# A change to a kernel

A Trainium2 kernel in raw Bass. Each change is traced through the code before it is run; then its result is given, and at the end why.

## The inputs

From the reference program:

~~~python
kernel_name = 'mk_adj_resnorm_d4_adj_r2_033fe9'
~~~

The reference program's inputs, by name, type and shape:

~~~text
x: float32 [4096, 128]
adj: float32 [4096, 4096]
L0_gnn_v_node_feats: float32 [4096, 128]
L0_gnn_uv_W1: float32 [128, 128]
L0_gnn_uv_b1: float32 [128]
L0_gnn_uv_W2: float32 [128, 128]
L0_gnn_uv_b2: float32 [128]
L0_gnn_uv_W3: float32 [128, 128]
L0_gnn_uv_b3: float32 [128]
L0_gnn_vu_W1: float32 [128, 128]
L0_gnn_vu_b1: float32 [128]
L0_gnn_vu_W2: float32 [128, 128]
L0_gnn_vu_b2: float32 [128]
L0_gnn_vu_W3: float32 [128, 128]
L0_gnn_vu_b3: float32 [128]
L1_gnn_W: float32 [128, 128]
L1_gnn_b: float32 [128]
L2_gnn_W: float32 [128, 128]
L2_gnn_b: float32 [128]
~~~

## The kernel

This version passes the check below. Parts that the changes do not touch are left out, as marked.

~~~python
from contextlib import ExitStack
from collections import namedtuple
import concourse.bass as bass
from concourse import mybir
NODES, FEATURES = 4096, 128
P = 128
BLOCK = 512
BLOCKS = NODES // BLOCK
HALF = BLOCKS // 2
TILES = BLOCK // P
NODE_TILES = NODES // P
GRANULE_TILES = 2
GRANULE = GRANULE_TILES * BLOCK
GRANULES_PER_BLOCK = TILES // GRANULE_TILES
RAW_SLOTS = 4
SPLIT_SLOTS = 4
LEAD = 3
ADJ_T = NODES // (TILES * BLOCK)
ADJ = ADJ_T + BLOCKS * BLOCKS
LN_EPS = 1e-5
LEAK = 0.01
# ... lines 22 to 38 stand in the diff
    Group(5, 1, 3, -1, (0, 1, 2, 3), (7, 6, 5, 4), (), False),
    Group(6, 0, 0, +1, (3, 2, 1, 0), (), (), True),
    Group(6, 1, 4, +1, (0, 1, 2, 3, 4, 5, 6, 7), (), (), False),
    Group(7, 0, 7, -1, (0, 1, 2, 3, 4, 5, 6, 7), (), (), False),
    Group(7, 1, 3, -1, (0, 1, 2, 3, 4, 5, 6, 7), (), (), False),
]
def blocks_of(group):
    return group.own + group.shared
def granules_of(group):
# ... lines 48 to 103 stand in the diff
    ds = bass.ds
    ctx = ExitStack()
    with ctx:
        def sb(name, shape, dt=f32):
            return ctx.enter_context(nc.sbuf_tensor(name, shape, dt))
        def bank_pair(name):
            return ctx.enter_context(nc.psum_tensor(name, [P, 2 * BLOCK], f32))
        def bank(name):
            return ctx.enter_context(nc.psum_tensor(name, [P, BLOCK], f32))
        def sem(name):
            return ctx.enter_context(nc.semaphore(name))
        raw = sb("raw", [P, RAW_SLOTS, TILES * BLOCK])
        mat_hi = sb("mat_hi", [P, SPLIT_SLOTS, GRANULE], f32r)
        mat_lo = sb("mat_lo", [P, SPLIT_SLOTS, GRANULE], f32r)
        u_hi = [sb(f"u_hi{k}", [P, NODES], f32r) for k in range(2)]
        u_lo = [sb(f"u_lo{k}", [P, NODES], f32r) for k in range(2)]
# ... lines 120 to 131 stand in the diff
        moments = sb("moments", [P, TILES, 2])
        wait_carrier = sb("wait_carrier", [P, 1])
        var_eps = sb("var_eps", [P, TILES])
        root = sb("root", [P, TILES])
        inv_root = sb("inv_root", [P, TILES])
        newton = sb("newton", [P, TILES])
        better_root = sb("better_root", [P, TILES])
        rstd = sb("rstd", [P, TILES])
        scale_out = sb("scale_out", [P, TILES])
        scale_in = sb("scale_in", [P, TILES])
# ... lines 142 to 150 left out
        conv1_scale = sb("conv1_scale", [P, NODE_TILES])
        conv2_scale = sb("conv2_scale", [P, NODE_TILES])
        col_sum = sb("col_sum", [P, NODE_TILES])
        col_zero = sb("col_zero", [P, NODE_TILES])
        col_safe = sb("col_safe", [P, NODE_TILES])
        col_inv = sb("col_inv", [P, NODE_TILES])
        col_not = sb("col_not", [P, NODE_TILES])
# ... lines 158 to 164 stand in the diff
        acc = bank_pair("acc")
        part = bank_pair("part")
        dense = [bank("dense0"), bank("dense1")]
        natural = bank("natural")
        projected = bank("projected")
        raw_loaded = [sem(f"raw_loaded{k}") for k in range(RAW_SLOTS)]
        x_loaded = [sem(f"x_loaded{k}") for k in range(BLOCKS)]
        constants_loaded = sem("constants_loaded")
        ones_set = sem("ones_set")
        hi_done = sem("hi_done")
        lo_done = sem("lo_done")
        granule_used = sem("granule_used")
        row_added = sem("row_added")
        evacuated = sem("evacuated")
        part_free = sem("part_free")
        dense_done = [sem(f"dense_done{k}") for k in range(3)]
        pre_ready = [sem(f"pre_ready{k}") for k in range(3)]
        act_ready = [sem(f"act_ready{k}") for k in range(3)]
# ... lines 183 to 189 stand in the diff
        normed = sem("normed")
        turned_done = sem("turned_done")
        turned_ready = sem("turned_ready")
        project_done = sem("project_done")
        saved = sem("saved")
        vector_step = sem("vector_step")
        degree_step = sem("degree_step")
        x_hi_ready = sem("x_hi_ready")
        x_split = sem("x_split")
        degree_summed = sem("degree_summed")
        degree_safe_ready = sem("degree_safe_ready")
        degree_root_ready = sem("degree_root_ready")
        degrees_ready = sem("degrees_ready")
        out_stored = sem("out_stored")
        def cols(block):
            return ds(block * BLOCK, BLOCK)
        def tile(t):
            return slice(t * P, (t + 1) * P)
        def bank_of(pair, n):
            return pair[:, ds((n & 1) * BLOCK, BLOCK)]
        def part_turn(turn):
            return before(turn.group, lambda g: 1 if g.shared else 0) + turn.i
        def partial_cols(turn):
            low = HALF if max(turn.group.first_out, turn.group.first_out + turn.group.step) >= HALF else 0
# ... lines 214 to 225 stand in the diff
                        sp.wait_ge(lo_done, GRANULES_PER_BLOCK * (number - RAW_SLOTS + 1))
                    sp.dma_start(raw[:, slot, :],
                                 stream[ds(turn.out * BLOCKS + (first + jb), 1), :, :].rearrange("o p n -> (o p) n"))\
                      .then_inc(raw_loaded[slot], 16)
            run_turns(sp, turn_loads)
        @block.gpsimd
        def _(pool):
            nc.gpsimd.memset(ones[:], 1.0).then_inc(ones_set, 1)
            pool.wait_ge(ones_set, 1)
            nc.gpsimd.memset(row_sums[:], 0.0).then_inc(row_added, 1)
            nc.gpsimd.memset(normed_n[:, 0:1], 0.0).then_inc(saved, 1)
            for sweep in range(KINDS.index(MLP_LAST), len(KINDS)):
                group = GROUPS[2 * sweep]
# ... lines 239 to 244 stand in the diff
                    else:
                        pool.dma_start(out[ds(out_block, 1), :, :].rearrange("o p n -> (o p) n"),
                                       normed_n[:]).then_inc(out_stored, 16)
                        pool.wait_ge(out_stored, 16 * (i + 1))
                        nc.gpsimd.tensor_tensor(pool_scratch[:], ones[:], ones[:], ALU.add).then_inc(saved, 1)
# ... lines 250 to 265 stand in the diff
                slot = block_place % RAW_SLOTS
                if k % GRANULES_PER_BLOCK == 0:
                    act.wait_ge(raw_loaded[slot], 16 * (turn_block_round(turn) + block_place // RAW_SLOTS + 1))
                if not (isinstance(number, int) and number < SPLIT_SLOTS):
                    act.wait_ge(granule_used, number - SPLIT_SLOTS + 1)
                start = (k % GRANULES_PER_BLOCK) * GRANULE
                if not is_counted(turn, k):
                    nc.scalar.activation(mat_hi[:, k % SPLIT_SLOTS, :], raw[:, slot, start:start + GRANULE],
                                         ACT.Copy).then_inc(hi_done, 1)
                    return
                for t in range(GRANULE_TILES):
                    jt = blocks_of(turn.group)[block_place] * TILES + (k % GRANULES_PER_BLOCK) * GRANULE_TILES + t
                    done = nc.scalar.activation(
                        mat_hi[:, k % SPLIT_SLOTS, t * BLOCK:(t + 1) * BLOCK],
                        raw[:, slot, start + t * BLOCK:start + (t + 1) * BLOCK], ACT.Copy,
                        accum_out=col_sums[:, jt, ds(turn.out, 1)])
                done.then_inc(hi_done, 1)
# ... lines 283 to 313 stand in the diff
                elif step == "turned":
# ... lines 315 to 344 stand in the diff
                                         ACT.Copy).then_inc(part_free, 1)
# ... lines 346 to 352 stand in the diff
                                            x_res[:, c * BLOCK:(c + 1) * BLOCK], ACT.Copy)
                done.then_inc(x_hi_ready, 1)
            split_x(0)
            for k in range(LEAD):
                granule(first, k)
# ... lines 358 to 368 stand in the diff
            def granule(turn, k):
                number = turn.granule0 + k
                slot = (k // GRANULES_PER_BLOCK) % RAW_SLOTS
                start = (k % GRANULES_PER_BLOCK) * GRANULE
                dve.wait_ge(hi_done, number + 1)
                if is_counted(turn, k):
                    g = turn.group
                    adds_before = (before(g, lambda q: len(q.counted) * TILES)
                                   + turn.i * len(g.counted) * TILES
                                   + sorted(g.counted).index(k // GRANULES_PER_BLOCK) * TILES
                                   + (k % GRANULES_PER_BLOCK) * GRANULE_TILES)
                    for t in range(GRANULE_TILES):
                        dve.wait_ge(row_added, adds_before + t + 1)
                        nc.vector.tensor_tensor(row_sums[:, cols(turn.out)], row_sums[:, cols(turn.out)],
                                                raw[:, slot, start + t * BLOCK:start + (t + 1) * BLOCK],
                                                ALU.add).then_inc(row_added, 1)
# ... lines 385 to 400 stand in the diff
                    nc.vector.scalar_tensor_tensor(act_t[:], pre_t[:], LEAK, pre_t[:], ALU.mult,
                                                   ALU.max).then_inc(act_ready[k], 1)
                elif step == "moments":
                    dve.wait_ge(natural_done, e + 1)
                    x_here = x_res[:, cols(where)]
                    if kind != MLP_LAST:
                        dve.wait_ge(saved, norm_tail + 1)
# ... lines 408 to 440 stand in the diff
                        signalled(nc.vector.bn_aggr(moments[:, c, :], stats[:, c, :]))
                    wait_own()
                    nc.vector.tensor_scalar(var_eps[:], moments[:, :, 1], LN_EPS, None,
                                            ALU.add).then_inc(var_ready, 1)
                elif step == "norm":
                    dve.wait_ge(root_ready, norm_tail + 1)
                    signalled(nc.vector.reciprocal(inv_root[:], root[:]))
                    wait_own()
                    signalled(nc.vector.scalar_tensor_tensor(newton[:], var_eps[:], 0.5, inv_root[:],
                                                             ALU.mult, ALU.mult))
                    wait_own()
                    signalled(nc.vector.scalar_tensor_tensor(better_root[:], root[:], 0.5, newton[:],
# ... lines 453 to 464 stand in the diff
                    assert count[0] == VECTOR_STEPS[kind], (kind, count[0])
# ... lines 466 to 482 stand in the diff
                    steps[0] += 1
                    instruction.then_inc(degree_step, 1)
                    dve.wait_ge(degree_step, steps[0])
                dve.wait_ge(degree_summed, 1)
                chained(nc.vector.tensor_scalar(degree[:], projected[:, 0:NODE_TILES], 1.0, None, ALU.add))
                chained(nc.vector.tensor_scalar(is_zero[:], degree[:], 0.0, None, ALU.is_equal))
                nc.vector.tensor_tensor(degree_safe[:], degree[:], is_zero[:], ALU.add)\
# ... lines 490 to 499 left out
                chained(nc.vector.scalar_tensor_tensor(degree_work[:], degree_safe[:], 0.5, degree_inv[:],
                                                       ALU.mult, ALU.mult))
                chained(nc.vector.scalar_tensor_tensor(degree_better[:], degree_root[:], 0.5, degree_work[:],
                                                       ALU.mult, ALU.add))
                chained(nc.vector.tensor_tensor(root_or_zero[:], degree_better[:], not_zero[:], ALU.mult))
                chained(nc.vector.reciprocal(conv2_scale[:], root_or_zero[:]))
                chained(nc.vector.reciprocal(degree_inv[:], degree_better[:]))
# ... lines 507 to 529 stand in the diff
                nc.vector.tensor_tensor(u_lo[0][:, here], x_res[:, here], u_hi[0][:, here].bitcast(f32),
                                        ALU.subtract).then_inc(x_split, 1)
                if c == BLOCKS - 1:
                    dve.wait_ge(x_split, BLOCKS)
                    nc.vector.memset(inv_root[:], 0.0).then_inc(u_ready, 1)
            split_x(0)
            for k in range(LEAD):
                granule(first, k)
                split_x(k + 1)
            for c in range(LEAD + 1, BLOCKS):
# ... lines 540 to 572 stand in the diff
                    done.then_inc(natural_done, 1)
                elif step == "turn_x":
                    pe.wait_ge(normed, norm_tail + 1)
                    for c in range(TILES):
                        done = nc.tensor.transpose(dense[1][:, tile(c)], normed_n[:, tile(c)], ident[:])
                    done.then_inc(turned_done, 1)
                elif step == "project":
# ... lines 580 to 585 stand in the diff
                    done.then_inc(project_done, 1)
            def sum_degrees():
                counted = sum(HALF * TILES * len(g.counted) for g in GROUPS)
                assert counted == BLOCKS * NODE_TILES
                pe.wait_ge(row_added, counted + 1)
                pe.wait_ge(ones_set, 1)
                for t in range(NODE_TILES):
                    done = nc.tensor.matmul(projected[:, t:t + 1], row_sums[:, tile(t)], ones[:],
                                            start=True, stop=True)
# ... lines 595 to 601 stand in the diff
                    if turn.fresh:
                        pe.wait_ge(u_ready, n)
                if group.shared:
                    pe.wait_ge(part_free, part_turn(turn) + 1)
                acc_out, part_out = bank_of(acc, n), bank_of(part, n)
                last_own, last_shared = len(group.own) - 1, len(blocks_of(group)) - 1
                for k in range(turn.granules):
                    place = k // GRANULES_PER_BLOCK
                    jb, shared = blocks_of(group)[place], place > last_own
                    if k % GRANULES_PER_BLOCK == 0:
                        if isinstance(n, int) and n == 0:
                            pe.wait_ge(x_split, place + 1)
                        elif (turn.fresh and place == last_own) or (group.shared and place == last_shared):
                            pe.wait_ge(u_ready, n + 1)
                    pe.wait_ge(lo_done, turn.granule0 + k + 1)
                    for target, parity in ((acc_out, here), (part_out, there))[:1 + shared]:
                        first_place = len(group.own) if target is part_out else 0
                        for t in range(GRANULE_TILES):
                            jt = jb * TILES + (k % GRANULES_PER_BLOCK) * GRANULE_TILES + t
                            start = place == first_place and k % GRANULES_PER_BLOCK == 0 and t == 0
                            stop = k == turn.granules - 1 and t == GRANULE_TILES - 1
                            strip = slice(t * BLOCK, (t + 1) * BLOCK)
                            hi, lo = mat_hi[:, k % SPLIT_SLOTS, strip], mat_lo[:, k % SPLIT_SLOTS, strip]
                            nc.tensor.matmul(target, u_hi[parity][:, tile(jt)], hi, start=start, stop=False)
                            nc.tensor.matmul(target, u_hi[parity][:, tile(jt)], lo, start=False, stop=False)
# ... lines 627 to 640 stand in the diff
    import numpy as np
    import concourse.bacc as bacc
    from concourse.bass_utils import run_bass_kernel_spmd
    a, x = np.asarray(adj), np.asarray(x)
    strip = (-1, P, TILES * BLOCK)
    arrays = {
        "stream": np.concatenate([
            x.reshape(ADJ_T, -1, P, FEATURES).transpose(0, 2, 1, 3).reshape(strip),
# ... lines 649 to 666 left out
~~~

## The check

Each version is built for the chip and then run in the instruction-level simulator with its race detector on. The run must end, and the outputs must be finite and agree with the reference within bounds. A version can fail by a data race, a semaphore race, a deadlock, NaN or inf, wrong values, a read of memory that it has not written, or a refusal by the build. The simulator fills memory that was never written with NaN and refuses most reads of bytes that still belong to an earlier tile. The race detector takes semaphore waits and drains, with what follows from them, as order. Queue order serves between TensorE's matmuls and transposes, except in the row-tile case below; on another engine it does not order a compute instruction's write after an earlier compute instruction's read, whatever the distance. It also counts as data races, when nothing orders them, two engines on one PSUM bank and 32-partition quadrant, reads included; two matmuls from different row tiles of one tiling mode into one bank and quadrant; and two Pool instructions in which different Q7 cores both read or both write the same 16 partitions, the cores being counted from each operand's start partition. A wait on an engine's compute instruction covers its earlier compute instructions. Most reads of SBUF or PSUM bytes last written under another tensor's name are refused, padding included.

## Change 1, to the kernel above

~~~diff
--- before.py
+++ after.py
@@ -22,17 +22,18 @@
 MLP_U, MLP_LAST, CONV_1, CONV_2, HYPER = range(5)
 KINDS = [MLP_U, MLP_U, MLP_U, MLP_U, MLP_LAST, CONV_1, CONV_2, HYPER]
 FIRST_NORMED = BLOCKS * KINDS.index(MLP_LAST)
+FIRST_SCALED = BLOCKS * KINDS.index(CONV_1)
 DEGREE_TURN = FIRST_NORMED
 Group = namedtuple("Group", "sweep second first_out step own shared counted adds_partial")
 GROUPS = [
     Group(0, 0, 0, +1, (0, 1, 2, 3, 4, 5, 6, 7), (), (), False),
-    Group(0, 1, 4, +1, (4, 5, 6, 7), (0, 1, 2, 3), (6, 7), False),
+    Group(0, 1, 4, +1, (4, 5, 6, 7), (0, 1, 2, 3), (2, 3, 6, 7), False),
     Group(1, 0, 7, -1, (4, 5, 6, 7), (), (), True),
-    Group(1, 1, 3, -1, (0, 1, 2, 3), (7, 6, 5, 4), (4, 5, 6, 7), False),
-    Group(2, 0, 0, +1, (3, 2, 1, 0), (), (2, 3), True),
+    Group(1, 1, 3, -1, (0, 1, 2, 3), (7, 6, 5, 4), (2, 3, 4, 5), False),
+    Group(2, 0, 0, +1, (3, 2, 1, 0), (), (), True),
     Group(2, 1, 4, +1, (6, 7, 4, 5), (0, 1, 2, 3), (2, 3, 4, 5), False),
-    Group(3, 0, 7, -1, (4, 5, 6, 7), (), (2, 3), True),
-    Group(3, 1, 3, -1, (0, 1, 2, 3), (7, 6, 5, 4), (2, 3), False),
+    Group(3, 0, 7, -1, (4, 5, 6, 7), (), (), True),
+    Group(3, 1, 3, -1, (2, 3, 0, 1), (7, 6, 5, 4), (2, 3, 6, 7), False),
     Group(4, 0, 0, +1, (3, 2, 1, 0), (), (), True),
     Group(4, 1, 4, +1, (4, 5, 6, 7), (0, 1, 2, 3), (), False),
     Group(5, 0, 7, -1, (4, 5, 6, 7), (), (), True),
@@ -48,56 +49,89 @@
     return GRANULES_PER_BLOCK * len(blocks_of(group))
 def before(group, count):
     return sum(HALF * count(g) for g in GROUPS[:GROUPS.index(group)])
-Turn = namedtuple("Turn", "group i n out tail tail_out kind fresh last granules granule0 block0")
-def turn_of(group, i, fresh=False, last=False):
-    n = BLOCKS * group.sweep + HALF * group.second + i
+Turn = namedtuple("Turn", "group i n out tails fresh last granules granule0 block0")
+Tail = namedtuple("Tail", "kind n out sweep stage")
+ALL, FIRST, SECOND = range(3)
+LONG_TAILS = (MLP_LAST, CONV_1)
+def turn_of(group, i, last=False):
+    sweep, per_turn = group.sweep, granules_of(group)
+    fresh = isinstance(i, int) and i == 0 and not group.second
+    first_of_group = isinstance(i, int) and i == 0
+    n = BLOCKS * sweep + HALF * group.second + i
     out = group.first_out + group.step * i
-    kind = None if fresh and group.sweep == 0 else KINDS[group.sweep - 1 if fresh else group.sweep]
-    return Turn(group, i, n, out, n - 1, out if fresh else out - group.step, kind, fresh, last,
-                granules_of(group), before(group, granules_of) + i * granules_of(group),
+    tails = []
+    if fresh:
+        if sweep:
+            tails.append(Tail(KINDS[sweep - 1], n - 1, out, sweep - 1, ALL))
+    else:
+        kind = KINDS[sweep]
+        split = kind in LONG_TAILS
+        second_turn = isinstance(i, int) and i == 1 and not group.second
+        if split and not second_turn and (not group.second or first_of_group):
+            tails.append(Tail(kind, n - 2, out - 2 * group.step, sweep, SECOND))
+        tails.append(Tail(kind, n - 1, out - group.step, sweep, FIRST if split and not group.second else ALL))
+    return Turn(group, i, n, out, tails, fresh, last, per_turn,
+                before(group, granules_of) + i * per_turn,
                 before(group, lambda g: len(blocks_of(g))) + i * len(blocks_of(group)))
 def run_turns(eng, body):
     for group in GROUPS:
+        split = KINDS[group.sweep] in LONG_TAILS
         at_end = group is GROUPS[-1]
-        if not group.second:
-            body(turn_of(group, 0, fresh=True))
-        with eng.Fori(0 if group.second else 1, HALF - 1 if at_end else HALF) as i:
+        start = (int(split) if group.second else 1 + split)
+        for i in range(start):
+            body(turn_of(group, i))
+        with eng.Fori(start, HALF - 1 if at_end else HALF) as i:
             body(turn_of(group, i))
         if at_end:
             body(turn_of(group, HALF - 1, last=True))
-def tensor_places(turn):
-    if turn.kind == MLP_U:
+def tensor_places(turn, tail):
+    if tail.kind == MLP_U:
         return {"dense1": 0, "dense2": 2, "dense3": 4, "natural": 5 if turn.fresh else 6}
-    if turn.kind == MLP_LAST:
+    if tail.kind == MLP_LAST:
         start = {"dense1": 0, "dense2": 2, "dense3": 4}
+        if tail.stage == SECOND:
+            return {"turn_x": 5, "project": 6}
+        if tail.stage == FIRST:
+            return start | {"natural": 7}
         if turn.fresh:
             return start | {"natural": 5, "turn_x": 5, "project": 5}
-        if turn.granules == 8:
-            return start | {"natural": 6, "turn_x": 7, "project": 7}
-        return start | {"natural": 6, "turn_x": 10, "project": 11}
-    if turn.kind == CONV_1:
-        return {"natural": 0} | ({"turn_x": 4, "project": 5} if turn.fresh else {"turn_x": 5, "project": 6})
+        return start | {"natural": 7, "turn_x": 10, "project": 11}
+    if tail.kind == CONV_1:
+        if tail.stage == SECOND:
+            return {"turn_x": 0, "project": 2}
+        if tail.stage == FIRST:
+            return {"natural": 1}
+        return {"natural": 1} | ({"turn_x": 4, "project": 5} if turn.fresh else {"turn_x": 9, "project": 11})
     return {"natural": 0}
-def split_places(turn):
-    end = turn.granules + LEAD
-    if turn.kind == MLP_U:
+def split_places(turn, tail):
+    if tail.kind == MLP_U:
         return {"leaky1": 5, "leaky2": 7, "leaky3": 9, "operand": 10 if turn.fresh else 11}
-    if turn.kind == MLP_LAST:
-        start = {"scales": 3, "leaky1": 5, "leaky2": 7, "leaky3": 9}
-        if turn.granules == 8:
-            at = 10 if turn.fresh else end
-            return start | {"moments": at, "root": at, "norm": at, "turned": at, "operand": at}
-        return start | {"moments": 11, "root": 11, "norm": 12, "turned": 13, "operand": 14}
-    if turn.kind == CONV_1:
-        start = {"scales": 3, "moments": 4, "norm": 5, "root": 6}
-        return start | ({"turned": 9, "operand": 10} if turn.fresh else {"turned": 10, "operand": 11})
-    if turn.kind == CONV_2:
-        return {"scales": 3, "moments": 4, "norm": 5, "root": 6, "operand": 8}
-    return {"scales": 3, "moments": 4, "norm": 5, "root": 6}
-VECTOR_STEPS = {MLP_U: 0, MLP_LAST: 12, CONV_1: 18, CONV_2: 18, HYPER: 15}
-def vector_steps_before(kind, tail):
-    first = BLOCKS * KINDS.index(kind)
-    return sum(BLOCKS * VECTOR_STEPS[k] for k in KINDS[:KINDS.index(kind)]) + (tail - first) * VECTOR_STEPS[kind]
+    if tail.kind == MLP_LAST:
+        start = {"leaky1": 4, "leaky2": 7, "leaky3": 9}
+        if tail.stage == SECOND:
+            return {"scale_in": 4, "moments": 4, "root": 6, "norm": 6, "turned": 10, "operand": 11}
+        if tail.stage == FIRST:
+            return start
+        if turn.fresh:
+            return start | {"scale_in": 4, "moments": 10, "root": 10, "norm": 10, "turned": 10, "operand": 10}
+        return start | {"scale_in": 12, "moments": 12, "root": 12, "norm": 12, "turned": 14, "operand": 15}
+    if tail.kind == CONV_1:
+        if tail.stage == SECOND:
+            return {"scale_in": 3, "turned": 4, "operand": 6}
+        if tail.stage == FIRST:
+            return {"scale_out": 3, "moments": 5, "root": 7, "norm": 8}
+        if turn.fresh:
+            return {"scale_out": 3, "scale_in": 3, "moments": 4, "root": 6, "norm": 5, "turned": 9, "operand": 10}
+        return {"scale_out": 3, "moments": 5, "root": 8, "norm": 8, "scale_in": 9, "turned": 13, "operand": 15}
+    if tail.kind == CONV_2:
+        return {"scale_out": 3, "moments": 4, "root": 6, "norm": 6, "operand": 8}
+    return {"scale_out": 3, "moments": 4, "root": 6, "norm": 6}
+def steps_at(turn, places, order, k):
+    return [(tail, step) for tail in turn.tails for step in order if places(turn, tail).get(step) == k]
+VECTOR_STEPS = {MLP_U: 0, MLP_LAST: 12, CONV_1: 16, CONV_2: 17, HYPER: 15}
+def vector_steps_before(tail):
+    kinds = KINDS[:tail.sweep]
+    return sum(BLOCKS * VECTOR_STEPS[k] for k in kinds) + (tail.n - BLOCKS * tail.sweep) * VECTOR_STEPS[tail.kind]
 def gnn_stack(nc, stream, weights, mlp_biases, conv_biases, identity, out):
     f32, f32r = mybir.dt.float32, mybir.dt.float32r
     ALU, ACT, AX = mybir.AluOpType, mybir.ActivationFunctionType, mybir.AxisListType
@@ -120,12 +154,14 @@
         partial = sb("partial", [P, HALF * BLOCK])
         x_res = sb("x_res", [P, NODES])
         row_sums = sb("row_sums", [P, NODES])
+        u_own = row_sums
         col_sums = sb("col_sums", [P, NODE_TILES, BLOCKS])
         out_t = sb("out_t", [P, BLOCK])
         pre_t = sb("pre_t", [P, BLOCK])
         act_t = sb("act_t", [P, BLOCK])
         sum_n = sb("sum_n", [P, BLOCK])
         conv_n = sb("conv_n", [P, BLOCK])
+        x_bias = sb("x_bias", [P, BLOCK])
         normed_n = sb("normed_n", [P, BLOCK])
         normed_t = sb("normed_t", [P, BLOCK])
         stats = sb("stats", [P, TILES, 6])
@@ -158,7 +194,7 @@
         hyper_scale = sb("hyper_scale", [P, NODE_TILES])
         w = sb("w", [P, 8, FEATURES])
         b_mlp = sb("b_mlp", [P, 6])
-        b_conv = sb("b_conv", [P, 2, FEATURES])
+        b_conv = sb("b_conv", [P, TILES + 1, FEATURES])
         ident = sb("ident", [P, P])
         ones = sb("ones", [P, 1])
         pool_scratch = sb("pool_scratch", [P, 1])
@@ -183,7 +219,10 @@
         natural_done = sem("natural_done")
         u_hi_ready = sem("u_hi_ready")
         u_ready = sem("u_ready")
-        scales_ready = sem("scales_ready")
+        scale_out_ready = sem("scale_out_ready")
+        scale_in_ready = sem("scale_in_ready")
+        u_own_ready = sem("u_own_ready")
+        x_bias_ready = sem("x_bias_ready")
         var_ready = sem("var_ready")
         root_ready = sem("root_ready")
         rstd_ready = sem("rstd_ready")
@@ -214,12 +253,19 @@
             return cols(turn.out - low)
         def is_counted(turn, k):
             return k < turn.granules and k // GRANULES_PER_BLOCK in turn.group.counted
+        CONSTANTS = 16 * (3 + TILES + 1)
         block = ctx.enter_context(nc.Block())
         @block.sync
         def _(sp):
+            def load_x(c):
+                sp.dma_start(x_res[:, c * BLOCK:(c + 1) * BLOCK],
+                             stream[c // TILES, :, (c % TILES) * BLOCK:(c % TILES + 1) * BLOCK])\
+                  .then_inc(x_loaded[c], 16)
             def turn_loads(turn):
                 first = ADJ if turn.group.sweep == len(KINDS) - 1 else ADJ_T
                 for place, jb in enumerate(blocks_of(turn.group)):
+                    if turn.fresh and turn.group.sweep == 0:
+                        load_x(place)
                     number = turn.block0 + place
                     slot = place % RAW_SLOTS
                     if not (isinstance(number, int) and number < RAW_SLOTS):
@@ -239,6 +285,12 @@
                 with pool.Fori(0, BLOCKS) as i:
                     tail = BLOCKS * sweep - FIRST_NORMED + i
                     out_block = group.first_out + group.step * i
+                    if KINDS[sweep] == CONV_1:
+                        pool.wait_ge(normed, tail)
+                        pool.wait_ge(saved, tail + 1)
+                        nc.gpsimd.tensor_tensor(x_bias[:], x_res[:, cols(out_block)],
+                                                b_conv[:, 0:TILES, :].rearrange("p t f -> p (t f)"),
+                                                ALU.add).then_inc(x_bias_ready, 1)
                     pool.wait_ge(normed, tail + 1)
                     if KINDS[sweep] != HYPER:
                         nc.gpsimd.tensor_copy(x_res[:, cols(out_block)], normed_n[:]).then_inc(saved, 1)
@@ -250,16 +302,6 @@
             pool.wait_ge(out_stored, 16 * BLOCKS)
         @block.scalar
         def _(act):
-            for c in range(BLOCKS):
-                act.dma_start(x_res[:, c * BLOCK:(c + 1) * BLOCK],
-                              stream[c // TILES, :, (c % TILES) * BLOCK:(c % TILES + 1) * BLOCK])\
-                   .then_inc(x_loaded[c], 16)
-            act.dma_start(w[:], weights).then_inc(constants_loaded, 16)
-            act.dma_start(b_mlp[:], mlp_biases).then_inc(constants_loaded, 16)
-            act.dma_start(ident[:], identity).then_inc(constants_loaded, 16)
-            for k in range(2):
-                act.dma_start(b_conv[:, k, :], conv_biases[k, :].partition_broadcast(P))\
-                   .then_inc(constants_loaded, 16)
             def granule(turn, k):
                 number = turn.granule0 + k
                 block_place = k // GRANULES_PER_BLOCK
@@ -283,31 +325,30 @@
             def turn_block_round(turn):
                 g = turn.group
                 return before(g, lambda q: len(blocks_of(q))) // RAW_SLOTS + turn.i * (len(blocks_of(g)) // RAW_SLOTS)
-            def tail_step(turn, step):
-                e, kind = turn.tail, turn.kind
+            def tail_step(tail, step):
+                e, kind = tail.n, tail.kind
                 norm_tail = e - FIRST_NORMED
-                sweep = turn.group.sweep - (1 if turn.fresh else 0)
                 if step in ("leaky1", "leaky2", "leaky3"):
                     k = int(step[-1]) - 1
-                    bias = (sweep % 2) * 3 + k
+                    bias = (tail.sweep % 2) * 3 + k
                     act.wait_ge(dense_done[k], e + 1)
                     nc.scalar.activation(pre_t[:], dense[k % 2][:], ACT.Identity,
                                          bias=b_mlp[:, bias:bias + 1]).then_inc(pre_ready[k], 1)
-                elif step == "scales":
+                elif step == "scale_out":
+                    act.wait_ge(normed, norm_tail)
+                    table = {CONV_1: conv1_scale, CONV_2: conv2_scale, HYPER: hyper_scale}[kind]
+                    nc.scalar.activation(scale_out[:], table[:, ds(tail.out * TILES, TILES)],
+                                         ACT.Copy).then_inc(scale_out_ready, 1)
+                elif step == "scale_in":
                     if kind == MLP_LAST:
                         act.wait_ge(degrees_ready, 1)
-                    if kind == HYPER:
-                        act.wait_ge(normed, norm_tail)
+                    table = {MLP_LAST: conv1_scale, CONV_1: conv2_scale}[kind]
+                    if norm_tail_is_first(norm_tail):
+                        made = nc.scalar.activation(scale_in[:], table[:, ds(tail.out * TILES, TILES)], ACT.Copy)
                     else:
-                        act.wait_ge(u_ready, e + 1)
-                    made = None
-                    if kind in (CONV_1, CONV_2, HYPER):
-                        table = {CONV_1: conv1_scale, CONV_2: conv2_scale, HYPER: hyper_scale}[kind]
-                        made = nc.scalar.activation(scale_out[:], table[:, ds(turn.tail_out * TILES, TILES)], ACT.Copy)
-                    if kind in (MLP_LAST, CONV_1):
-                        table = {MLP_LAST: conv1_scale, CONV_1: conv2_scale}[kind]
-                        made = nc.scalar.activation(scale_in[:], table[:, ds(turn.tail_out * TILES, TILES)], ACT.Copy)
-                    made.then_inc(scales_ready, 1)
+                        act.wait_ge(u_own_ready, norm_tail)
+                        made = nc.scalar.activation(scale_in[:], table[:, ds(tail.out * TILES, TILES)], ACT.Copy)
+                    made.then_inc(scale_in_ready, 1)
                 elif step == "root":
                     act.wait_ge(var_ready, norm_tail + 1)
                     nc.scalar.activation(root[:], var_eps[:], ACT.Sqrt).then_inc(root_ready, 1)
@@ -315,30 +356,43 @@
                     act.wait_ge(turned_done, norm_tail + 1)
                     nc.scalar.activation(normed_t[:], dense[1][:], ACT.Copy).then_inc(turned_ready, 1)
                 elif step == "operand":
-                    target = u_hi[(sweep + 1) % 2]
+                    target = u_hi[(tail.sweep + 1) % 2]
                     if kind == MLP_U:
                         act.wait_ge(natural_done, e + 1)
-                        done = nc.scalar.activation(target[:, cols(turn.tail_out)], natural[:], ACT.Copy)
+                        source = natural[:]
                     elif kind == CONV_2:
                         act.wait_ge(normed, norm_tail + 1)
-                        done = nc.scalar.activation(target[:, cols(turn.tail_out)], normed_n[:], ACT.Copy)
+                        source = normed_n[:]
                     else:
                         act.wait_ge(project_done, norm_tail + 1)
-                        act.wait_ge(scales_ready, norm_tail + 1)
+                        act.wait_ge(scale_in_ready, norm_tail + 1)
                         for c in range(TILES):
                             done = nc.scalar.activation(
-                                target[:, ds(turn.tail_out * BLOCK + c * P, P)], projected[:, tile(c)],
+                                u_own[:, ds(tail.out * BLOCK + c * P, P)], projected[:, tile(c)],
                                 ACT.Copy, scale=scale_in[:, c:c + 1])
-                    done.then_inc(u_hi_ready, 1)
+                        done.then_inc(u_own_ready, 1)
+                        act.wait_ge(u_own_ready, norm_tail + 1)
+                        source = u_own[:, cols(tail.out)]
+                    nc.scalar.activation(target[:, cols(tail.out)], source, ACT.Copy).then_inc(u_hi_ready, 1)
+            def norm_tail_is_first(norm_tail):
+                return isinstance(norm_tail, int) and norm_tail == 0
+            def load_constants():
+                act.dma_start(b_mlp[:], mlp_biases).then_inc(constants_loaded, 16)
+                act.dma_start(w[:], weights).then_inc(constants_loaded, 16)
+                act.dma_start(ident[:], identity).then_inc(constants_loaded, 16)
+                for k in range(TILES + 1):
+                    act.dma_start(b_conv[:, k, :], conv_biases[k // TILES, :].partition_broadcast(P))\
+                       .then_inc(constants_loaded, 16)
             def split_turn(turn):
-                places = split_places(turn) if turn.kind is not None else {}
-                order = ("scales", "leaky1", "leaky2", "leaky3", "root", "turned", "operand")
+                order = ("scale_out", "scale_in", "leaky1", "leaky2", "leaky3", "root", "turned", "operand")
                 for k in range(LEAD, turn.granules + LEAD + 1):
-                    for step in order:
-                        if places.get(step) == k:
-                            tail_step(turn, step)
+                    for tail, step in steps_at(turn, split_places, order, k):
+                        tail_step(tail, step)
                     if k < turn.granules + (0 if turn.last else LEAD):
                         granule(turn, k)
+                if not turn.group.adds_partial:
+                    act.wait_ge(granule_used, turn.granule0 + turn.granules)
+                    nc.scalar.activation(out_t[:], bank_of(acc, turn.n), ACT.Copy).then_inc(evacuated, 1)
                 if turn.group.shared:
                     act.wait_ge(granule_used, turn.granule0 + turn.granules)
                     nc.scalar.activation(partial[:, partial_cols(turn)], bank_of(part, turn.n),
@@ -346,7 +400,7 @@
                 if isinstance(turn.n, int) and turn.n == DEGREE_TURN:
                     act.wait_ge(degree_safe_ready, 1)
                     nc.scalar.activation(degree_root[:], degree_safe[:], ACT.Sqrt).then_inc(degree_root_ready, 1)
-            first = turn_of(GROUPS[0], 0, fresh=True)
+            first = turn_of(GROUPS[0], 0)
             def split_x(c):
                 act.wait_ge(x_loaded[c], 16)
                 done = nc.scalar.activation(u_hi[0][:, c * BLOCK:(c + 1) * BLOCK],
@@ -358,11 +412,12 @@
                 split_x(k + 1)
             for c in range(LEAD + 1, BLOCKS):
                 split_x(c)
-            act.wait_ge(constants_loaded, 16 * 5)
-            nc.scalar.activation(root[:], b_mlp[:, 0:TILES], ACT.Copy).then_inc(part_free, 2)
+            load_constants()
+            nc.scalar.activation(root[:], x_res[:, 0:TILES], ACT.Copy).then_inc(part_free, 2)
+            act.wait_ge(constants_loaded, CONSTANTS)
             run_turns(act, split_turn)
-            finale = turn_of(GROUPS[-1], HALF)
-            for step in ("scales", "root"):
+            finale, = turn_of(GROUPS[-1], HALF).tails
+            for step in ("scale_out", "root"):
                 tail_step(finale, step)
         @block.vector
         def _(dve):
@@ -385,16 +440,15 @@
                 nc.vector.tensor_tensor(mat_lo[:, k % SPLIT_SLOTS, :], raw[:, slot, start:start + GRANULE],
                                         mat_hi[:, k % SPLIT_SLOTS, :].bitcast(f32),
                                         ALU.subtract).then_inc(lo_done, 1)
-            def tail_step(turn, step, count):
-                e, kind, where = turn.tail, turn.kind, turn.tail_out
+            def tail_step(tail, step, count):
+                e, kind, where = tail.n, tail.kind, tail.out
                 norm_tail = e - FIRST_NORMED
-                sweep = turn.group.sweep - (1 if turn.fresh else 0)
-                here, there = sweep % 2, (sweep + 1) % 2
+                there = (tail.sweep + 1) % 2
                 def signalled(instruction):
                     count[0] += 1
                     instruction.then_inc(vector_step, 1)
                 def wait_own():
-                    dve.wait_ge(vector_step, vector_steps_before(kind, e) + count[0])
+                    dve.wait_ge(vector_step, vector_steps_before(tail) + count[0])
                 if step in ("leaky1", "leaky2", "leaky3"):
                     k = int(step[-1]) - 1
                     dve.wait_ge(pre_ready[k], e + 1)
@@ -408,33 +462,29 @@
                     if kind == MLP_LAST:
                         signalled(nc.vector.tensor_tensor(sum_n[:], natural[:], x_here, ALU.add))
                     elif kind in (CONV_1, CONV_2):
-                        signalled(nc.vector.tensor_tensor(sum_n[:], natural[:],
-                                                          u_hi[here][:, cols(where)].bitcast(f32), ALU.add))
+                        signalled(nc.vector.tensor_tensor(conv_n[:], natural[:], u_own[:, cols(where)], ALU.add))
                         wait_own()
-                        signalled(nc.vector.tensor_tensor(conv_n[:], sum_n[:],
-                                                          u_lo[here][:, cols(where)].bitcast(f32), ALU.add))
-                        wait_own()
-                        dve.wait_ge(scales_ready, norm_tail + 1)
+                        dve.wait_ge(scale_out_ready, e - FIRST_SCALED + 1)
+                        if kind == CONV_1:
+                            dve.wait_ge(x_bias_ready, e - FIRST_SCALED + 1)
                         for c in range(TILES):
                             signalled(nc.vector.scalar_tensor_tensor(
                                 sum_n[:, tile(c)], conv_n[:, tile(c)], scale_out[:, c:c + 1],
-                                b_conv[:, kind - CONV_1, :], ALU.mult, ALU.add))
-                        wait_own()
-                        if kind == CONV_1:
-                            signalled(nc.vector.tensor_tensor(conv_n[:], sum_n[:], x_here, ALU.add))
-                        else:
-                            signalled(nc.vector.scalar_tensor_tensor(conv_n[:], sum_n[:], 0.0, x_here,
+                                x_bias[:, tile(c)] if kind == CONV_1 else b_conv[:, TILES, :],
+                                ALU.mult, ALU.add))
+                        if kind == CONV_2:
+                            wait_own()
+                            signalled(nc.vector.scalar_tensor_tensor(sum_n[:], sum_n[:], 0.0, x_here,
                                                                      ALU.max, ALU.add))
                     else:
-                        dve.wait_ge(scales_ready, norm_tail + 1)
+                        dve.wait_ge(scale_out_ready, e - FIRST_SCALED + 1)
                         for c in range(TILES):
                             signalled(nc.vector.scalar_tensor_tensor(
                                 sum_n[:, tile(c)], natural[:, tile(c)], scale_out[:, c:c + 1],
                                 x_res[:, ds(where * BLOCK + c * P, P)], ALU.mult, ALU.add))
-                    summed = conv_n if kind in (CONV_1, CONV_2) else sum_n
                     wait_own()
                     for c in range(TILES):
-                        signalled(nc.vector.bn_stats(stats[:, c, :], summed[:, tile(c)]))
+                        signalled(nc.vector.bn_stats(stats[:, c, :], sum_n[:, tile(c)]))
                     wait_own()
                     nc.vector.memset(wait_carrier[:], 0.0)
                     for c in range(TILES):
@@ -453,12 +503,16 @@
                                                              ALU.mult, ALU.add))
                     wait_own()
                     dve.wait_ge(saved, norm_tail + 1)
+                    turned = KINDS.index(CONV_2) * BLOCKS - FIRST_NORMED
+                    if kind in LONG_TAILS and not (isinstance(norm_tail, int) and norm_tail == 0):
+                        dve.wait_ge(turned_done, norm_tail)
+                    elif kind not in LONG_TAILS:
+                        dve.wait_ge(turned_done, turned)
                     rstd_made = nc.vector.reciprocal(rstd[:], better_root[:])
                     rstd_made.then_inc(rstd_ready, 1)
                     dve.wait_ge(rstd_ready, norm_tail + 1)
-                    summed = conv_n if kind in (CONV_1, CONV_2) else sum_n
                     for c in range(TILES):
-                        done = nc.vector.tensor_scalar(normed_n[:, tile(c)], summed[:, tile(c)],
+                        done = nc.vector.tensor_scalar(normed_n[:, tile(c)], sum_n[:, tile(c)],
                                                        moments[:, c, 0:1], rstd[:, c:c + 1],
                                                        ALU.subtract, ALU.mult)
                     done.then_inc(normed, 1)
@@ -466,17 +520,9 @@
                 elif step == "operand":
                     dve.wait_ge(u_hi_ready, e + 1)
                     high, low = u_hi[there], u_lo[there]
-                    if kind in (MLP_U, CONV_2):
-                        source = natural if kind == MLP_U else normed_n
-                        done = nc.vector.tensor_tensor(low[:, cols(where)], source[:],
-                                                       high[:, cols(where)].bitcast(f32), ALU.subtract)
-                    else:
-                        for c in range(TILES):
-                            here_c = ds(where * BLOCK + c * P, P)
-                            done = nc.vector.scalar_tensor_tensor(
-                                low[:, here_c], projected[:, tile(c)], scale_in[:, c:c + 1],
-                                high[:, here_c].bitcast(f32), ALU.mult, ALU.subtract)
-                    done.then_inc(u_ready, 1)
+                    source = {MLP_U: natural[:], CONV_2: normed_n[:]}.get(kind, u_own[:, cols(where)])
+                    nc.vector.tensor_tensor(low[:, cols(where)], source, high[:, cols(where)].bitcast(f32),
+                                            ALU.subtract).then_inc(u_ready, 1)
             def degrees():
                 steps = [0]
                 def chained(instruction):
@@ -507,23 +553,20 @@
                 nc.vector.tensor_tensor(conv1_scale[:], degree_inv[:], not_zero[:], ALU.mult)\
                   .then_inc(degrees_ready, 1)
             def split_turn(turn):
-                places = split_places(turn) if turn.kind is not None else {}
-                count = [0]
+                order = ("leaky1", "leaky2", "leaky3", "moments", "norm", "operand")
+                counts = {tail.stage: [0] for tail in turn.tails}
                 for k in range(LEAD, turn.granules + LEAD + 1):
-                    for step in ("leaky1", "leaky2", "leaky3", "moments", "norm", "operand"):
-                        if places.get(step) == k:
-                            tail_step(turn, step, count)
+                    for tail, step in steps_at(turn, split_places, order, k):
+                        tail_step(tail, step, counts[tail.stage])
                     if k < turn.granules + (0 if turn.last else LEAD):
                         granule(turn, k)
-                dve.wait_ge(granule_used, turn.granule0 + turn.granules)
                 if turn.group.adds_partial:
+                    dve.wait_ge(granule_used, turn.granule0 + turn.granules)
                     nc.vector.tensor_tensor(out_t[:], bank_of(acc, turn.n), partial[:, partial_cols(turn)],
                                             ALU.add).then_inc(evacuated, 1)
-                else:
-                    nc.vector.tensor_copy(out_t[:], bank_of(acc, turn.n)).then_inc(evacuated, 1)
                 if isinstance(turn.n, int) and turn.n == DEGREE_TURN:
                     degrees()
-            first = turn_of(GROUPS[0], 0, fresh=True)
+            first = turn_of(GROUPS[0], 0)
             def split_x(c):
                 dve.wait_ge(x_hi_ready, c + 1)
                 here = slice(c * BLOCK, (c + 1) * BLOCK)
@@ -540,33 +583,32 @@
                 split_x(c)
             nc.vector.memset(newton[:], 0.0).then_inc(evacuated, 1)
             run_turns(dve, split_turn)
-            finale = turn_of(GROUPS[-1], HALF)
+            finale, = turn_of(GROUPS[-1], HALF).tails
             count = [0]
             for step in ("moments", "norm"):
                 tail_step(finale, step, count)
         @block.tensor
         def _(pe):
-            def tail_step(turn, step):
-                e, kind = turn.tail, turn.kind
+            def tail_step(tail, step):
+                e, kind = tail.n, tail.kind
                 norm_tail = e - FIRST_NORMED
-                sweep = turn.group.sweep - (1 if turn.fresh else 0)
                 if step in ("dense1", "dense2", "dense3"):
                     k = int(step[-1]) - 1
                     if k == 0:
                         pe.wait_ge(evacuated, e + 2)
                     else:
                         pe.wait_ge(act_ready[k - 1], e + 1)
-                    nc.tensor.matmul(dense[k % 2][:], w[:, (sweep % 2) * 3 + k, :], (act_t if k else out_t)[:],
+                    nc.tensor.matmul(dense[k % 2][:], w[:, (tail.sweep % 2) * 3 + k, :], (act_t if k else out_t)[:],
                                      start=True, stop=True).then_inc(dense_done[k], 1)
                 elif step == "natural":
                     if kind in (MLP_U, MLP_LAST):
                         pe.wait_ge(act_ready[2], e + 1)
                     else:
                         pe.wait_ge(evacuated, e + 2)
-                    if kind == HYPER:
+                    if kind == MLP_U or isinstance(norm_tail, int) and norm_tail == 0:
+                        pe.wait_ge(u_ready, e + 1)
+                    else:
                         pe.wait_ge(normed, norm_tail)
-                    else:
-                        pe.wait_ge(u_ready, e + 1)
                     source = act_t if kind in (MLP_U, MLP_LAST) else out_t
                     for c in range(TILES):
                         done = nc.tensor.transpose(natural[:, tile(c)], source[:, tile(c)], ident[:])
@@ -580,6 +622,8 @@
                     pe.wait_ge(turned_ready, norm_tail + 1)
                     if kind == MLP_LAST:
                         pe.wait_ge(degrees_ready, 1)
+                    if not (isinstance(norm_tail, int) and norm_tail == 0):
+                        pe.wait_ge(u_own_ready, norm_tail)
                     for c in range(TILES):
                         done = nc.tensor.matmul(projected[:, tile(c)], normed_t[:, tile(c)],
                                                 w[:, 6 if kind == MLP_LAST else 7, :], start=True, stop=True)
@@ -595,7 +639,6 @@
                 done.then_inc(degree_summed, 1)
             def products(turn):
                 group, n = turn.group, turn.n
-                places = tensor_places(turn) if turn.kind is not None else {}
                 here, there = group.sweep % 2, (group.sweep + 1) % 2
                 if not (isinstance(n, int) and n == 0):
                     pe.wait_ge(evacuated, n)
@@ -627,14 +670,15 @@
                             done = nc.tensor.matmul(target, u_lo[parity][:, tile(jt)], hi,
                                                     start=False, stop=stop)
                     done.then_inc(granule_used, 1)
-                    for step in ("dense1", "dense2", "dense3", "natural", "turn_x", "project"):
-                        if places.get(step) == k:
-                            tail_step(turn, step)
+                    if isinstance(n, int) and n == 0 and k == turn.granules - 1:
+                        pe.wait_ge(constants_loaded, CONSTANTS)
+                    order = ("dense1", "dense2", "dense3", "natural", "turn_x", "project")
+                    for tail, step in steps_at(turn, tensor_places, order, k):
+                        tail_step(tail, step)
                     if k == LEAD and isinstance(n, int) and n == DEGREE_TURN:
                         sum_degrees()
-            pe.wait_ge(constants_loaded, 16 * 5)
             run_turns(pe, products)
-            tail_step(turn_of(GROUPS[-1], HALF), "natural")
+            tail_step(turn_of(GROUPS[-1], HALF).tails[0], "natural")
 def kernel(x, adj, L0_gnn_v_node_feats, L0_gnn_uv_W1, L0_gnn_uv_b1, L0_gnn_uv_W2, L0_gnn_uv_b2,
            L0_gnn_uv_W3, L0_gnn_uv_b3, L0_gnn_vu_W1, L0_gnn_vu_b1, L0_gnn_vu_W2, L0_gnn_vu_b2,
            L0_gnn_vu_W3, L0_gnn_vu_b3, L1_gnn_W, L1_gnn_b, L2_gnn_W, L2_gnn_b):
~~~

### Trace

1. Hunks in order.
- Tables: `FIRST_SCALED` is added. `counted` moves in the groups of sweeps 0 to 3, and the `own` order of (3,1) changes.
- `Turn` holds a list of `Tail`s. MLP_LAST and CONV_1 tails may split into FIRST and SECOND stages, `run_turns` peels more turns, and the place tables and `VECTOR_STEPS` change.
- `u_own = row_sums`, `x_bias` is new, and `b_conv` grows to 5 rows.
- Semaphores `scale_out_ready`, `scale_in_ready`, `u_own_ready` and `x_bias_ready` replace `scales_ready`.
- SP: `load_x` issues the x loads, interleaved with the raw loads.
- Pool: an `x_bias` add for CONV_1.
- ACT: x loads removed, constants loaded later, `scale_out`/`scale_in` split, `operand` goes through `u_own`, and `acc` is evacuated to `out_t` when there is no partial.
- DVE: shorter `moments`, `norm` waits on `turned_done`, `operand` reads `u_own`, and evacuation happens only with partials.
- PE: `natural` waits on `normed`, `project` waits on `u_own_ready`, and the constants wait moves to turn 0, last granule.

2. Counted coverage. Outputs 4 to 7: (0,1) places 2,3,6,7 are blocks 6,7,2,3; (2,1) places 2,3,4,5 are 4,5,0,1. Outputs 3 to 0: (1,1) gives 2,3,7,6; (3,1) gives 0,1,5,4. Each block is counted once. The total is 4 groups * 4 * 4 * 4 = 256 = 8*32, so the assertion holds. No counted place is below 2, so the three lead granules (places 0 and 1) stay uncounted. Closed.

3. Split tails. At n=34, SECOND is tail 32 and FIRST is tail 33. At n=36, out=4, SECOND is tail 34 with out 2 and ALL is tail 35 with out 3. These match outputs 0,1,2,3 of (4,0). Vector steps: MLP_LAST 1+4+4+3=12; CONV_1 1+4+8+3=16; CONV_2 17; HYPER 15. They agree with the table.

4. Does PE at n=36 read block 2 of the next operand too early? It is place 6, k=12. The DVE `operand` of tail 34 sits at split k=11, ahead of granules 11 and 12, and PE waits `lo_done` for granule 12. Block 3 at k=14 waits `u_ready` 37, which is tail 35's increment. Closed by these two waits.

5. `u_own` over `row_sums`: the first write is in tail 32's operand, after `project_done`. PE issued that project after `degrees_ready`, which follows `sum_degrees` reading the sums. `projected` is rewritten only after `u_own_ready >= norm_tail`, and DVE no longer reads it in the tail. `u_own` and `row_sums` are one tensor, so the name is the same.

6. `evacuated` now has two incrementers. Turn 0's ACT increment waits `granule_used` 16. That needs `lo_done` from DVE granules issued after the `newton` memset, so the initial increment is ordered first. Later, PE waits `evacuated >= e + 2` at place 0, 1 or (for fresh or non-fresh dense work) earlier than a turn's last granule, ordering turn n's increment before turn n+1's. Closed.

7. Pool `x_bias`: `normed >= tail` covers the previous DVE reader, and `saved >= tail + 1` covers Pool's own earlier copy. `b_conv` is loaded well before, through PE's wait `constants_loaded, CONSTANTS`. CONSTANTS = 16*8, and `load_constants` starts 3+5=8 DMAs. Agreed.

8. Start-up, SP queue. Group 0, i=0 is fresh with sweep 0, and `block0` is 0, a plain integer. For each place the stream is `load_x(place)`, then for `number >= 4` the wait `sp.wait_ge(lo_done, GRANULES_PER_BLOCK * (number - RAW_SLOTS + 1))`, then the raw load. GRANULES_PER_BLOCK = 4//2 = 2.
- places 0 to 3: x0..x3 and raw 0..3, no wait.
- place 4: x4, wait `lo_done >= 2`, raw 4.
- place 5: x5, wait `lo_done >= 4`, raw 5.
- place 6: x6, wait `lo_done >= 6`, raw 6.
- place 7: x7, wait `lo_done >= 8`.
So x6 is issued only after four granules have been subtracted. Is a fourth granule available before x6 is needed?

9. Start-up, ACT queue, unchanged order: `split_x(0)`; granule 0, `split_x(1)`; granule 1, `split_x(2)`; granule 2, `split_x(3)`; then `for c in range(LEAD + 1, BLOCKS): split_x(c)`, that is c = 4,5,6,7. Each `split_x(c)` begins with `act.wait_ge(x_loaded[c], 16)`. Granule 3 is issued only from `run_turns(act, split_turn)`, after `split_x(7)`. At `split_x(6)`, `hi_done` is therefore 3.

10. DVE: each granule begins with `dve.wait_ge(hi_done, number + 1)` and ends with one `lo_done` increment. With `hi_done` at 3, `lo_done` reaches at most 3. DVE has the same preamble and stops at `split_x(6)` on `x_hi_ready >= 7`, which ACT has not given. In the printed code no other instruction increments `lo_done`.

11. The cycle: SP holds at place 5 for `lo_done >= 4`; `lo_done` 4 needs granule 3 from ACT; ACT holds in `split_x(6)` for `x_loaded[6]`; that DMA is behind SP's wait. Could another engine start x6? The ACT loop of x loads is deleted and `load_x` appears only on SP. Could the SP wait be skipped at place 5? Its guard excludes only numbers below 4. Could granule 3 precede `split_x(6)`? The printed preamble has `range(LEAD)` with LEAD = 3. Nothing opens the cycle. The old code issued all eight x loads on ACT before any granule, so the same preamble was harmless there.

12. PE cannot help either: its first places need only `x_split` and `lo_done`, and it consumes granules 0 to 2, then waits `lo_done >= 4`. `granule_used` is not what blocks ACT.

13. Remaining places: `project` 6 against `turned` 10, and `turn_x` 10 against `norm` 12, lie within the five-granule distance that four split slots allow. On DVE, rewrites of `sum_n` and `normed_n` follow waits on `vector_step`, `natural_done` or `turned_done`. No earlier race appears in the start-up that does run, since x0..x5 and the three granules keep their semaphores.

14. Weighing: the start-up cycle is certain on every schedule and is met before any tail runs. The forecast is a hang with SP at `lo_done >= 4`, ACT at `x_loaded[6]`, DVE at `x_hi_ready >= 7` and PE at `lo_done >= 4`.

Verdict before the run: it deadlocks (chance of passing: 3 in 100).

### Result

The version deadlocked.

~~~text
DeadlockException: Deadlock detected!
simulate(): machine quiescent with 31 timeline(s) still parked — deadlock:
  core 0 I-11932: parked on SemWait { wait: SyncWait { sync_type: semaphore, id: 139, ant_name: Some("normed"), wait_mode: sem_ge_reg, wait_value: None, wait_reg: Some("Pool_tmp_1665") }, receive_overhead_ns: 8 }
  core 0 I-1766: parked on SemWait { wait: SyncWait { sync_type: semaphore, id: 110, ant_name: Some("x_loaded6"), wait_mode: sem_ge_imm, wait_value: Some(16), wait_reg: None }, receive_overhead_ns: 8 }
  core 0 I-4672: parked on SemWait { wait: SyncWait { sync_type: semaphore, id: 146, ant_name: Some("x_hi_ready"), wait_mode: sem_ge_imm, wait_value: Some(7), wait_reg: None }, receive_overhead_ns: 7 }
[cut]
~~~

## Trying a fix

Steps 8 to 11 found it: `x_loaded6` at 16 is ACT's wait in `split_x(6)`, `x_hi_ready` at 7 is DVE's; `normed` is Pool, waiting downstream. The message is cut before SP. `load_x(6)` and `load_x(7)` must be issued before place 5's wait.

~~~diff
--- before.py
+++ after.py
@@ -265,6 +265,7 @@
                 first = ADJ if turn.group.sweep == len(KINDS) - 1 else ADJ_T
                 for place, jb in enumerate(blocks_of(turn.group)):
-                    if turn.fresh and turn.group.sweep == 0:
-                        load_x(place)
+                    if turn.fresh and turn.group.sweep == 0 and place < RAW_SLOTS:
+                        for c in range(2 * place, 2 * place + 2):
+                            load_x(c)
                     number = turn.block0 + place
                     slot = place % RAW_SLOTS
~~~

Places 0 to 3 now issue x0 to x7 in pairs, and none of them waits on `lo_done`. ACT can finish `split_x(7)` and reach granule 3, so `lo_done` passes 4. Each `x_loaded[c]` still rises once by 16, and no space is added. The risk is a race or stall in the split tails, which the hang kept from running; the waits printed for `sum_n`, `normed_n` and `u_own` appear to hold, so passing is likely. Chance of passing: 82 in 100.

The patched version passed the check.

The run confirms the cure in the simulator: the start-up completes, and the tails that the hang hid pass too; nothing was run on a chip. No wait is added or weakened. The patch gives up only the pairing of one x load with one raw load: the raw loads of places 0 to 3 each follow two x loads, and places 4 to 7 carry none. No other printed place needs mending.

## Why change 1 failed

The rule comes from the code: a load queued behind a wait must not be needed to meet that wait. Before the change, ACT issued all eight x loads ahead of its first granule, so no slot-reuse wait on SP stood before any of them. A chip would hang too, since these are the program's own semaphore waits; not run there.

The trace in hindsight. The forecast was right, and by the real cause; steps 8 to 11 decided it. The message confirms the ACT wait at 16 and the DVE wait at 7. The waits given for SP and PE are in no printed part of it and stay derived from the code. The deadlocked run hardly reached the later work that steps 2 to 7 and 13 weigh; only the patched version, which differs only in where the x loads stand in SP's queue, put it to the test.

To carry over. When loads move to a queue that also holds waits, compare each wait's count with what the other engines can produce before they need a load queued behind that wait.
